# A change to a kernel

A Trainium2 kernel in raw Bass. Each change is traced through the code before it is run; then its result is given, and at the end why.

## The inputs

From the reference program:

~~~python
kernel_name = 'mk_prb_d4_jaxref_r8_6cdce6'
~~~

The reference program's inputs, by name, type and shape:

~~~text
L0_attn_x: float32 [2, 512, 256]
L0_attn_q_kernel: float32 [256, 256]
L0_attn_k_kernel: float32 [256, 64]
L0_attn_v_kernel: float32 [256, 64]
L0_attn_out_kernel: float32 [256, 256]
L0_ffn_router_w: float32 [256, 8]
L0_ffn_w1: float32 [8, 256, 512]
L0_ffn_v1: float32 [8, 256, 512]
L0_ffn_w2: float32 [8, 512, 256]
L1_attn_wq: float32 [256, 256]
L1_attn_bq: float32 [256]
L1_attn_wk: float32 [256, 256]
L1_attn_bk: float32 [256]
L1_attn_wv: float32 [256, 256]
L1_attn_bv: float32 [256]
L1_attn_wo: float32 [256, 256]
L1_attn_bo: float32 [256]
L1_ffn_SU_ug: float32 [256]
L1_ffn_SU_dp: float32 [1024]
L1_ffn_Wscale_ug: float32 [2048]
L1_ffn_Wscale_dp: float32 [256]
L1_ffn_W_up: float32 [1024, 256]
L1_ffn_W_gate: float32 [1024, 256]
L1_ffn_W_down: float32 [256, 1024]
L2_attn_Wq: float32 [256, 256]
L2_attn_bq: float32 [256]
L2_attn_Wk: float32 [256, 256]
L2_attn_bk: float32 [256]
L2_attn_Wv: float32 [256, 256]
L2_attn_bv: float32 [256]
L2_attn_Wo: float32 [256, 256]
L2_attn_bo: float32 [256]
L2_ffn_Wg: float32 [8, 256]
L2_ffn_W1: float32 [8, 128, 256]
L2_ffn_W2: float32 [8, 256, 128]
L2_ffn_W3: float32 [8, 128, 256]
L2_ffn_bias: float32 [8]
L3_attn_W_qkvz: float32 [256, 12288]
L3_attn_W_ba: float32 [256, 64]
L3_attn_conv_kernel: float32 [4, 1, 8192]
L3_attn_A_log: float32 [32]
L3_attn_dt_bias: float32 [32]
L3_attn_norm_weight: float32 [128]
L3_attn_W_out: float32 [4096, 256]
L3_ffn_lut: float32 [16]
L3_ffn_gate_idx: int32 [688, 256]
L3_ffn_up_idx: int32 [688, 256]
L3_ffn_down_idx: int32 [256, 688]
~~~

## The kernel

This version passes the check below. Parts that the changes do not touch are left out, as marked.

~~~python
from contextlib import ExitStack
import numpy as np
import concourse.bass as bass
from concourse import mybir
F32 = mybir.dt.float32
I32 = mybir.dt.int32
U32 = mybir.dt.uint32
ALU = mybir.AluOpType
ACT = mybir.ActivationFunctionType
AX = mybir.AxisListType
P = 128
B, T, C = 2, 512, 256
N = B * T
KC = C // P
TT = N // P
NH, HD = 16, 16
HP = 32
HG = P // HP
NG = NH // HG
BANK = 512
class Stage:
    stale = []
    def __init__(self, nc, name):
        self.nc, self.name, self.ctx, self.sem_ctx, self.sems = nc, name, ExitStack(), ExitStack(), []
# ... lines 25 to 39 left out
    def sem(self, name):
        self.sems.append(self.sem_ctx.enter_context(self.nc.semaphore(f"{self.name}_{name}")))
        return self.sems[-1]
def layer_norm(nc, name, ps, x, xn, mean_of, ident, ahead=None):
    with Stage(nc, name) as s:
# ... lines 45 to 51 left out
        ST = T // P
        with nc.Block() as block:
# ... lines 54 to 59 left out
            def _(pe):
# ... lines 61 to 72 left out
                for b in range(B):
                    pe.wait_ge(rstd_ready, b + 1)
                    for q in range(ST):
                        tt = b * ST + q
# ... lines 77 to 80 left out
            def _(dve):
# ... lines 82 to 92 left out
                for b in range(B):
                    dve.wait_ge(spread, b + 1)
                    dve.wait_ge(squared, KC * (b + 1))
                    for k in range(KC):
                        part = slice(b * T, (b + 1) * T)
                        dve.tensor_tensor(xn[:, k, part], xn[:, k, part], ps[:, 2 * B + b, :],
                                          ALU.mult).then_inc(normed, 1)
            @block.scalar
            def _(act):
                for b in range(B):
                    for k in range(KC):
                        act.wait_ge(centred, KC * b + k + 1)
                        part = slice(b * T, (b + 1) * T)
                        act.activation(square[:, k, part], xn[:, k, part],
# ... lines 107 to 113 left out
E_ALL = 8
TOP = 2
SLOT_TILES = 2 * N // P + E_ALL - 1
ROW = C + 4
class Look:
    def __init__(self, s, d, weights, first, entries, buf=None):
        self.weights, self.first, self.d = weights, first, d
        buf = buf or s.buf
        self.index_in = buf("index_in", [P, LOOKED], I32)
        self.table, self.entry = buf("table", [P, LUT]), buf("entry", [P, LUT])
        self.term = buf("term", [P, 2, LOOKED // 4])
        self.t_loaded, self.summed, self.term_ready = s.sem("t_loaded"), s.sem("summed"), s.sem("term_ready")
        self.units = 4 * entries
# ... lines 127 to 135 left out
    def unit(self, dve, n, done, e):
        q = n % 4
        part = slice(q * LOOKED // 4, (q + 1) * LOOKED // 4)
        dve.tensor_scalar(self.term[:, n % 2, :], self.index_in[:, part], self.entry[:, bass.ds(e, 1)],
                          self.table[:, bass.ds(e, 1)], ALU.is_equal, ALU.mult).then_inc(self.term_ready, 1)
        dve.wait_ge(self.term_ready, done + 1)
        dve.wait_ge(self.summed, done + 1)
# ... lines 143 to 153 stand in the diff
        self.strict, self.ones = s.buf("strict", [P, P]), s.buf("ones", [P, P])
        self.limit, self.segment = s.buf("limit", [P, E_ALL]), s.buf("segment", [P, E_ALL * TT])
        self.tile_no = s.buf("tile_no", [P, SLOT_TILES])
        self.choice, self.prob = s.buf("choice", [P, TT, E_ALL]), s.buf("prob", [P, TT, E_ALL])
        self.best, self.where = s.buf("best", [P, TT, 8]), s.buf("where", [P, TT, 8], U32)
        self.index, self.also = s.buf("index", [P, TT, 8]), s.buf("also", [P, TT, E_ALL])
        self.pick, self.part = s.buf("pick", [P, TOP, TT, E_ALL]), s.buf("part", [P, TOP, TT, E_ALL])
        self.taken = s.buf("taken", [P, TT, E_ALL])
        self.share, self.norm = s.buf("share", [P, TOP, TT]), s.buf("norm", [P, TT])
        self.count, self.upto = s.buf("count", [P, E_ALL, TT]), s.buf("upto", [P, E_ALL, TT])
        self.over, self.tiles = s.buf("over", [P, E_ALL, E_ALL]), s.buf("tiles", [P, E_ALL])
        self.ends, self.starts = s.buf("ends", [P, E_ALL]), s.buf("starts", [P, E_ALL])
        self.slot, self.slots_f = s.buf("slot", [P, TT, E_ALL]), s.buf("slots_f", [P, TOP, TT])
        self.slots = s.buf("slots", [P, TOP, TT], U32)
        self.past, self.of_tile = s.buf("past", [P, SLOT_TILES, E_ALL]), s.buf("of_tile", [P, SLOT_TILES])
        self.expert = s.buf("expert", [P, SLOT_TILES], I32)
        self.row = s.buf("row", [P, TOP, TT, ROW])
        (self.w_loaded, self.r_loaded, self.filled, self.logits_ready, self.r_step, self.prob_ready) = (
            s.sem("r_w_loaded"), s.sem("r_loaded"), s.sem("r_filled"), s.sem("logits_ready"), s.sem("r_step"),
            s.sem("prob_ready"))
        (self.ranks_ready, self.rows_psum, self.row_ready, self.scattered) = (
            s.sem("ranks_ready"), s.sem("rows_psum"), s.sem("row_ready"), whole.sem(name + "_scattered"))
        self.landed = whole.sem(name + "_landed")
# ... lines 177 to 181 left out
    def load_rest(self, sp):
        d = self.d
        sp.dma_start(self.order[:, :, :], d["order"]).then_inc(self.r_loaded, 16)
        sp.dma_start(self.strict[:, :], d["strict"]).then_inc(self.r_loaded, 16)
        sp.dma_start(self.ones[:, :], d["ones"]).then_inc(self.r_loaded, 16)
        sp.dma_start(self.limit[:, :], d["limit"]).then_inc(self.r_loaded, 16)
# ... lines 188 to 199 stand in the diff
        return 16 * (self.RESTS + self.by_sigmoid)
    def logits(self, pe, ps, bank, xn):
        pe.wait_ge(self.w_loaded, 16)
        for tt in range(TT):
            for k in range(KC):
                mm = pe.matmul(ps[:, bank, tt * E_ALL:(tt + 1) * E_ALL], xn[:, k, tt * P:(tt + 1) * P],
                               self.wr[:, k, :], start=k == 0, stop=k == KC - 1)
        mm.then_inc(self.logits_ready, 1)
    def turn_rows(self, pe, ps, bank, xn, ident, p):
        if p >= 2:
            pe.wait_ge(self.row_ready, p - 1)
        for tt in (2 * p, 2 * p + 1):
            for k in range(KC):
                at = tt % 2 * C + k * P
                mm = pe.transpose(ps[:, bank, at:at + P], xn[:, k, tt * P:(tt + 1) * P], ident[:, :])
        mm.then_inc(self.rows_psum, 1)
    def ranks(self, pe, ps, bank):
        pe.wait_ge(self.r_step, 8)
        pe.matmul(ps[:, bank, 64:128], self.strict[:, :], self.taken[:, :, :].rearrange("p t e -> p (t e)"),
                  start=True, stop=True)
        pe.matmul(ps[:, bank, 128:192], self.ones[:, :], self.taken[:, :, :].rearrange("p t e -> p (t e)"),
                  start=True, stop=True).then_inc(self.ranks_ready, 1)
    def weigh(self, act, ps, bank):
        if self.by_sigmoid:
# ... lines 224 to 229 left out
    def take_rows(self, act, ps, bank, p):
        act.wait_ge(self.rows_psum, p + 1)
        of = ps[:, bank, :].rearrange("p (t c) -> p t c", c=C)
        act.activation(self.row[:, :, 2 * p:2 * p + 2, 0:C], of.unsqueeze(1).broadcast_to([P, TOP, 2, C]),
                       ACT.Copy).then_inc(self.row_ready, 1)
    def choose(self, dve, ps, bank):
        step = self.r_step
        dve.wait_ge(self.r_loaded, self.loaded())
        dve.wait_ge(self.logits_ready, 1)
        logits = ps[:, bank, 0:TT * E_ALL].rearrange("p (t e) -> p t e", e=E_ALL)
        if self.by_sigmoid:
            dve.wait_ge(self.prob_ready, 1)
            dve.tensor_tensor(self.choice[:, :, :], self.prob[:, :, :],
                              self.bias[:, :].unsqueeze(1).broadcast_to([P, TT, E_ALL]), ALU.add).then_inc(step, 1)
# ... lines 244 to 246 left out
        for tt in range(TT):
            last = dve.max(self.best[:, tt, :], self.choice[:, tt, :])
        last.then_inc(step, 1)
        dve.wait_ge(step, 2)
        for tt in range(TT):
            last = dve.max_index(self.where[:, tt, :], self.best[:, tt, :], self.choice[:, tt, :])
        last.then_inc(step, 1)
        dve.wait_ge(step, 3)
        dve.tensor_tensor(self.also[:, :, :], self.choice[:, :, :],
                          self.best[:, :, 0:1].broadcast_to([P, TT, E_ALL]), ALU.subtract).then_inc(step, 1)
        dve.tensor_copy(self.index[:, :, :], self.where[:, :, :]).then_inc(step, 1)
        dve.wait_ge(step, 5)
        for k in range(TOP):
            dve.tensor_tensor(self.pick[:, k, :, :], self.order[:, :, :],
                              self.index[:, :, k:k + 1].broadcast_to([P, TT, E_ALL]), ALU.is_equal).then_inc(step, 1)
# ... lines 262 to 264 left out
    def share_out(self, dve):
# ... lines 266 to 268 left out
        dve.tensor_tensor(self.part[:, :, :, :], self.pick[:, :, :, :],
                          self.prob[:, :, :].unsqueeze(1).broadcast_to([P, TOP, TT, E_ALL]),
# ... lines 271 to 274 left out
        dve.tensor_tensor(self.norm[:, :], self.share[:, 0, :], self.share[:, 1, :], ALU.add).then_inc(step, 1)
        dve.wait_ge(step, 11)
        dve.reciprocal(self.norm[:, :], self.norm[:, :]).then_inc(step, 1)
        dve.wait_ge(step, 12)
        dve.tensor_tensor(self.row[:, :, :, C], self.share[:, :, :],
                          self.norm[:, :].unsqueeze(1).broadcast_to([P, TOP, TT]), ALU.mult).then_inc(step, 1)
    def place(self, dve, ps, bank):
# ... lines 282 to 290 left out
        dve.tensor_tensor(self.over[:, :, :], self.upto[:, :, TT - 1:TT].broadcast_to([P, E_ALL, E_ALL]),
                          self.limit[:, :].unsqueeze(1).broadcast_to([P, E_ALL, E_ALL]), ALU.is_gt).then_inc(step, 1)
# ... lines 293 to 301 left out
        dve.scalar_tensor_tensor(self.count[:, :, :], self.starts[:, :].unsqueeze(2).broadcast_to([P, E_ALL, TT]),
# ... lines 303 to 307 left out
        dve.tensor_tensor(self.part[:, :, :, :], self.pick[:, :, :, :],
                          self.slot[:, :, :].unsqueeze(1).broadcast_to([P, TOP, TT, E_ALL]),
# ... lines 310 to 313 left out
        dve.tensor_copy(self.slots[:, :, :], self.slots_f[:, :, :]).then_inc(step, 1)
        dve.tensor_tensor(self.past[:, :, :], self.tile_no[:, :].unsqueeze(2).broadcast_to([P, SLOT_TILES, E_ALL]),
                          self.ends[:, :].unsqueeze(1).broadcast_to([P, SLOT_TILES, E_ALL]),
# ... lines 317 to 319 left out
        dve.wait_ge(step, 27)
        dve.tensor_scalar(self.expert[:, :], self.of_tile[:, :], float(E_ALL - 1), None, ALU.min).then_inc(step, 1)
# ... lines 322 to 329 stand in the diff
                                    self.row[:, k, tt, :], None).then_inc(self.scattered, 16)
LUT = 16
WIDE = 688
WF = -(-WIDE // P)
# ... lines 334 to 341 stand in the diff
        E_ROW = 2 * KC * FF + FT * C
        arena = -(-nc.sbuf_base // 64) * 64
# ... lines 344 to 359 left out
        xs = at("xs", [P, XS, ROW], 129.25)
# ... lines 361 to 363 left out
        look = Look(s, d, looked_up, 0, LUT // 2, lambda name, shape, dtype=F32: at(
            name, shape, {"index_in": 96, "term": 113, "table": 149.5, "entry": 149.625}[name], dtype))
        q_loaded, k_loaded, o_loaded, filled = (
            s.sem("q_loaded"), s.sem("k_loaded"), s.sem("o_loaded"), s.sem("filled"))
# ... lines 368 to 379 left out
        xs_loaded = [s.sem(f"xs_loaded{v}") for v in range(XS)]
# ... lines 381 to 383 left out
        gt_psum, gt_ready, y_psum, y_ready, landed = (
            s.sem("gt_psum"), s.sem("gt_ready"), s.sem("y_psum"), s.sem("y_ready"), route.landed)
        total_loaded, total_psum, sums_added = s.sem("total_loaded"), s.sem("total_psum"), s.sem("sums_added")
        NT = 2 * B * NG
        ST = T // P
# ... lines 389 to 391 left out
        V_BANK, ROUTE_BANK, SWAP_BANK, MIXED_BANK = 3, 7, 4, 6
# ... lines 393 to 397 left out
        TILES = SLOT_TILES
# ... lines 399 to 411 left out
        with nc.Block() as block:
            @block.sync
            def _(sp):
# ... lines 415 to 425 left out
                PARTS = ((0, "f0_w1", KC), (KC * FF, "f0_w3", KC), (2 * KC * FF, "f0_w2", FT))
                def load_part(e, j):
                    first, name, parts = PARTS[j]
                    sp.dma_start(w[:, e, first:first + KC * FF].rearrange("p (k n) -> p k n", n=KC * FF // parts),
                                 d[name][e, :, :].rearrange("(k p) n -> p k n", p=P)).then_inc(w_loaded[e], 16)
                def load_rows(i):
                    if i >= XS:
                        sp.wait_ge(landed, 16 * (i - XS + 1))
                    sp.dma_start(xs[:, i % XS, :], route.rows[i * P:(i + 1) * P, :]).then_inc(xs_loaded[i % XS], 16)
# ... lines 435 to 438 left out
                sp.wait_ge(route.scattered, 16 * TOP * TT)
# ... lines 440 to 450 left out
                sp.wait_ge(landed, 16 * TILES)
# ... lines 452 to 456 left out
            def _(pe):
# ... lines 458 to 494 left out
                def scores(gr):
# ... lines 496 to 502 left out
                    for j in range(HG):
                        rows = slice(j * HP, (j + 1) * HP)
                        pe.matmul(ps[:, score_bank[HG * gr + j], :], qk[rows, i, 1, st * P:(st + 1) * P],
                                  qk[rows, i, 0, :], start=True, stop=True).then_inc(score_ready, 1)
# ... lines 507 to 527 left out
                def turn_x(i):
                    pe.wait_ge(xs_loaded[i % XS], 16 * (i // XS + 1))
# ... lines 530 to 561 left out
                def down(i, e):
# ... lines 563 to 565 left out
                    else:
                        pe.wait_ge(y_ready, i - 1)
# ... lines 568 to 636 left out
                pe.wait_ge(gated_ready, TILES)
# ... lines 638 to 645 left out
            def _(act):
                def take_std(r):
                    act.wait_ge(rms_ready, r + 1)
                    if r == 0:
                        act.wait_ge(filled, 2)
# ... lines 651 to 689 left out
                def take_y(i):
# ... lines 691 to 693 left out
                    act.activation(y[:, i % 2, :], ps[:, Y + i % 2, 0:C], ACT.Copy,
                                   scale=xs[:, i % XS, C:C + 1]).then_inc(y_ready, 1)
# ... lines 696 to 706 left out
            def _(pool):
# ... lines 708 to 733 left out
                for tt in range(TT):
                    pool.wait_ge(probs_used, HG * (4 + 3 * tt))
                    route.scatter(pool, tt)
                for i in range(TILES):
                    pool.wait_ge(y_ready, i + 1)
# ... lines 739 to 744 left out
            def _(dve):
                dve.memset(eps[:, :], 1e-6).then_inc(filled, 1)
                dve.memset(values[:, :, :], 1.0).then_inc(filled, 1)
                look.clear(dve)
                route.choose(dve, ps, ROUTE_BANK)
                dve.wait_ge(filled, 2)
                dve.wait_ge(v_ready, 1)
                for b in range(B):
                    for g in range(NG):
                        first = (b * NG + g) * ST
# ... lines 755 to 819 left out
                for i in range(TILES):
# ... lines 821 to 823 left out
                    while units * (TILES - LOOK_FROM) < look.units * (i + 1 - LOOK_FROM):
                        look.unit(dve, units, units, units // 4)
                        units += 1
                for b in range(B):
                    for m in range(KC):
# ... lines 829 to 835 stand in the diff
        wv, wo = s.buf("wv", [P, KC, C]), s.buf("wo", [P, NG, C])
        bq, bk, bo = s.buf("bq", [P, NG]), s.buf("bk", [P, NG]), s.buf("bo", [P, KC])
# ... lines 838 to 840 left out
        sums_of, ident, floor = s.buf("sums_of", [P, P]), s.buf("ident", [P, P]), s.buf("floor", [P, P])
        above = s.buf("above", [P, P])
        qk_loaded, v_loaded, loaded = s.sem("qk_loaded"), s.sem("v_loaded"), s.sem("loaded")
        def load(sp):
# ... lines 845 to 848 left out
            for to, of in ((floor, "floor"), (ident, "ident"), (above, "above")):
# ... lines 850 to 855 left out
        norm(load)
# ... lines 857 to 874 left out
        ST = T // P
# ... lines 876 to 878 left out
        SETS, RING = 3, 6
        Q_BANK, K_BANK = 6, 7
        TOP_ROW = HD + 2
        def pair(n):
# ... lines 883 to 885 left out
        with nc.Block() as block:
# ... lines 887 to 892 left out
            def _(pe):
# ... lines 894 to 911 left out
                def project_v(t):
# ... lines 913 to 915 left out
                    for half in range(2):
                        tt = 2 * t + half
# ... lines 918 to 922 left out
                def row_scores(u):
# ... lines 924 to 929 left out
                    for n in (2 * u, 2 * u + 1):
                        for c in range(2):
                            j = n % 2 * 2 + c
                            rows = slice(j * HP, (j + 1) * HP)
# ... lines 934 to 946 left out
                def scores(u):
# ... lines 948 to 957 left out
                    for n in (2 * u, 2 * u + 1):
                        for c in range(2):
                            j = n % 2 * 2 + c
                            rows = slice(j * HP, (j + 1) * HP)
# ... lines 962 to 1104 left out
            def _(dve):
# ... lines 1106 to 1108 left out
                def row_top(n):
                    i, qt, half = pair(n)
# ... lines 1111 to 1115 left out
                    dve.tensor_tensor(own, own, above[:, :].unsqueeze(1).broadcast_to([P, 2, P]),
# ... lines 1117 to 1128 left out
                for n in range(ALL_UNITS):
                    i, kt, half = pair(n)
                    dve.wait_ge(score_psum, n + 1)
                    at = ps[:, banks(ALL_UNITS + n), 0:P]
                    dve.tensor_tensor(at, at, floor[:, :].unsqueeze(1).broadcast_to([P, 2, P]),
# ... lines 1134 to 1142 left out
                for b in range(B):
                    for m in range(KC):
                        dve.wait_ge(out_psum, b * KC + m + 1)
# ... lines 1146 to 1156 stand in the diff
        def load(sp):
            route.load_first(sp)
            sp.dma_start(w[:, :, :, :], d["a2_w"].rearrange("q (k p) n -> p q k n", p=P)).then_inc(loaded, 16)
            sp.dma_start(bias[:, :, :], d["a2_bias"]).then_inc(loaded, 16)
# ... lines 1161 to 1166 stand in the diff
        val = s.buf("val", [P, KC * B, T])
        total = s.buf("total", [P, KC * B, T])
        XS, DEEP = 6, 3
# ... lines 1170 to 1176 stand in the diff
            s.sem("phi_ready"), s.sem("val_ready"), s.sem("kv_ready"), s.sem("total_ready"),
            s.sem("ctx_ready"), s.sem("out_ready"), s.sem("added"))
        xs_loaded = [s.sem(f"xs_loaded{v}") for v in range(XS)]
# ... lines 1180 to 1187 stand in the diff
        RING, ROW_BANK, ROUTE_BANK = 5, 5, 7
        OUT_BANK = (0, 1, 5, 6)
        XT, H, GT, Y = (2, 3), (4, 7), (0, 1), (5, 6)
        TILES = SLOT_TILES
        def tile(t):
            return KINDS[t // (KC * B)], t // B % KC, t % B
        with nc.Block() as block:
            @block.sync
            def _(sp):
# ... lines 1197 to 1199 left out
                            "e p n -> p e n")).then_inc(e_loaded, 16)
                sp.dma_start(w_down[:, :, :], d["f2_w2"].rearrange("e p n -> p e n")).then_inc(e_loaded, 16)
# ... lines 1202 to 1224 stand in the diff
                    if t >= RING:
                        done = t - RING + 1
                        pe.wait_ge(relu_ready, min(done, 2 * KC * B))
                        if done > 2 * KC * B:
                            pe.wait_ge(val_ready, done - 2 * KC * B)
                    for k in range(KC):
# ... lines 1231 to 1238 stand in the diff
                    if b:
                        pe.wait_ge(route.row_ready, TT // 2)
# ... lines 1241 to 1245 left out
                def turn_x(i):
                    pe.wait_ge(xs_loaded[i % XS], 16 * (i // XS + 1))
                    if i >= 2:
                        pe.wait_ge(xt_ready, i - 1)
                    for k in range(KC):
                        mm = pe.transpose(ps[:, XT[i % 2], k * P:(k + 1) * P], xs[:, i % XS, k * P:(k + 1) * P],
                                          ident[:, :])
                    mm.then_inc(xt_psum, 1)
                def up(i, e):
# ... lines 1255 to 1259 left out
                    for k in range(KC):
                        mm = pe.matmul(ps[:, H[i % 2], 0:2 * FF], xt[:, i % DEEP, k, :], w_up[:, bass.ds(e, 1), k, :],
                                       start=k == 0, stop=k == KC - 1)
                    mm.then_inc(h_psum, 1)
                def turn_gated(i):
# ... lines 1265 to 1269 left out
                    pe.transpose(ps[:, GT[i % 2], 0:P], gated[:, i % DEEP, :], ident[:, :]).then_inc(gt_psum, 1)
                def down(i, e):
# ... lines 1272 to 1274 left out
                    else:
                        pe.wait_ge(y_ready, i - 1)
                    pe.matmul(ps[:, Y[i % 2], 0:C], gt[:, i % DEEP, :], w_down[:, bass.ds(e, 1), :],
# ... lines 1278 to 1290 left out
                for i in range(-1, TILES + 1):
                    if i + 1 < TILES:
                        expert[i + 1] = expert_of(i + 1)
                        up(i + 1, expert[i + 1])
                    if 2 <= i + 3 < TILES:
                        turn_x(i + 3)
                    if 0 <= i < TILES:
# ... lines 1298 to 1300 left out
                def turn_sums(b):
                    for m in range(KC):
                        for q in range(TT // B):
                            tt = b * TT // B + q
                            pe.wait_ge(both_added, tt // 2 + 1)
                            mm = pe.transpose(ps[:, XT[m] if b == 0 else H[m], q * P:(q + 1) * P],
                                              got[:, 0, tt, m * P:(m + 1) * P], ident[:, :])
                        mm.then_inc(sum_psum, 1)
                pe.wait_ge(xt_ready, TILES)
                turn_sums(0)
                pe.wait_ge(gated_ready, TILES)
                turn_sums(1)
            @block.scalar
            def _(act):
                route.weigh(act, ps, ROUTE_BANK)
# ... lines 1316 to 1338 left out
                    if i >= 2:
                        act.wait_ge(gated_ready, i - 1)
                    act.activation(act_h[:, i % 2, :], ps[:, H[i % 2], 0:FF], ACT.Silu).then_inc(silu_ready, 1)
# ... lines 1342 to 1348 stand in the diff
                take_x(1)
                for i in range(-1, TILES + 1):
                    if i + 1 < TILES:
                        silu(i + 1)
                    if 2 <= i + 3 < TILES:
                        take_x(i + 3)
                    if 0 <= i - 1:
                        take_y(i - 1)
            @block.gpsimd
# ... lines 1358 to 1369 stand in the diff
                route.choose(dve, ps, ROUTE_BANK)
                route.share_out(dve)
                route.place(dve, ps, ROUTE_BANK)
# ... lines 1373 to 1379 left out
                dve.wait_ge(filled, 1)
# ... lines 1381 to 1414 left out
                for i in range(TILES + 1):
                    if i < TILES:
                        gate(i)
# ... lines 1418 to 1424 stand in the diff
                    if pair % 2:
                        b = pair // 2
# ... lines 1427 to 1431 left out
class HadamardWeights:
    INTER = 1024
    def __init__(self, s, d):
        FT = self.INTER // P
        self.d = d
        self.gate, self.up = s.buf("w_gate", [P, KC, self.INTER]), s.buf("w_up", [P, KC, self.INTER])
        self.raw, self.mid = s.buf("w_raw", [P, FT, C]), s.buf("w_mid", [P, FT, C])
        self.had = s.buf("had", [P, P])
        self.su_ug, self.su_dp = s.buf("su_ug", [P, KC]), s.buf("su_dp", [P, FT])
        self.sc_up, self.sc_gate, self.sc_dp = (
            s.buf("sc_up", [P, FT]), s.buf("sc_gate", [P, FT]), s.buf("sc_dp", [P, KC]))
        self.small, self.w_loaded, self.down_loaded = s.sem("small"), s.sem("w_loaded"), s.sem("down_loaded")
        self.w_step = s.sem("w_step")
    def load(self, sp):
        d = self.d
        for to, of in ((self.su_ug, "f1_su_ug"), (self.had, "hadamard"), (self.su_dp, "f1_su_dp"),
                       (self.sc_up, "f1_sc_up"), (self.sc_gate, "f1_sc_gate"), (self.sc_dp, "f1_sc_dp")):
            sp.dma_start(to[:, :], d[of]).then_inc(self.small, 16)
        sp.dma_start(self.raw[:, :, :], d["f1_w_down"].rearrange("(f p) n -> p f n", p=P)).then_inc(self.down_loaded, 16)
        for to, of in ((self.gate, "f1_w_gate"), (self.up, "f1_w_up")):
# ... lines 1452 to 1454 left out
        for n, (of, to) in enumerate(((self.raw, self.mid), (self.mid, self.raw), (self.raw, self.mid))):
# ... lines 1456 to 1462 left out
def hadamard_layer(nc, s, ps, d, x, xn, looked_up, weights):
    INTER = 1024
    FT = INTER // P
# ... lines 1466 to 1470 left out
    signed, mixed = s.buf("signed", [P, KC, N]), s.buf("mixed", [P, KC, N])
    xh = s.buf("xh", [P, KC, N])
    act_h, gated = s.buf("act_h", [P, 2, T]), s.buf("gated", [P, 4, T])
    look = Look(s, d, looked_up, LUT // 2, LUT // 2)
# ... lines 1475 to 1479 left out
    TILES = FT * B
    with nc.Block() as block:
# ... lines 1482 to 1537 left out
        def _(dve):
# ... lines 1539 to 1557 left out
            for b in range(B):
                dve.wait_ge(down_done, TILES - B + b + 1)
# ... lines 1560 to 1563 left out
KH, VPK = 16, 2
VH = KH * VPK
TAPS = 4
CH = T // P
PR = B * VPK
def delta_and_looked_up(nc, ps, d, x, xn, norm, looked_up):
# ... lines 1570 to 1575 left out
    SB = 16
    NB = P // SB
# ... lines 1578 to 1581 left out
    t_dram = nc.dram_tensor("a3_t_dram", (2, P, 2, PR, SB), F32).ap()
    g_dram = nc.dram_tensor("a3_g_dram", (TT * VH, P), F32).ap()
    with Stage(nc, "a3") as s:
# ... lines 1585 to 1587 left out
        ident, upto, strict, floor = (s.buf(n, [P, P]) for n in ("ident", "upto", "strict", "floor"))
# ... lines 1589 to 1634 left out
        sums, var, rstd = s.buf("sums", [P, PR]), s.buf("var", [P, PR]), s.buf("rstd", [P, PR])
# ... lines 1636 to 1642 left out
        (filled,) = sems("filled")
# ... lines 1644 to 1686 left out
        def gate(kind, w, r):
            tt, vh = r // VPK * CH + w % CH, w // CH * VPK + r % VPK
# ... lines 1689 to 1708 left out
        with nc.Block() as block:
            @block.sync
            def _(sp):
                def load_gates(w):
# ... lines 1713 to 1716 left out
                    rows = g_dram.rearrange("(b c n) t -> c b n t", b=B, c=CH)[c, :, VPK * h:VPK * (h + 1), :]
                    sp.dma_start(gc_rows[:, w % 2, :, :].rearrange("p (b v) t -> p b v t", b=B),
                                 rows.partition_broadcast(P)).then_inc(gc_loaded[w % 2], 16)
# ... lines 1720 to 1737 left out
                def gather(w):
                    sp.wait_ge(sub_done, w + 1)
                    rows = t_dram[w % 2].rearrange("(b j) k r c -> b j k r c", b=NB)
# ... lines 1741 to 1784 left out
            def _(pe):
# ... lines 1786 to 1793 left out
                def project_z(g, n, to):
                    if n == 0:
                        pe.wait_ge(wz_loaded, 16 * g + 16)
                    for i in range(2):
                        tt = 2 * n + i
# ... lines 1799 to 1821 left out
                def make_scores(w):
                    before = parts_of(w - 3)
                    if before:
                        wait_part(pe, before[len(before) // 2 * 2 - 1])
# ... lines 1826 to 1978 left out
                def f_raise(t):
                    f, b, rows = f_tile(t)
# ... lines 1981 to 1997 left out
                def f_lower(t):
                    f, b, rows = f_tile(t)
# ... lines 2000 to 2098 left out
            def _(act):
# ... lines 2100 to 2157 left out
                def square(w):
# ... lines 2159 to 2161 left out
                    for r in range(PR):
                        act.activation(sq[:, r, :], xf[:, r, :], ACT.Square,
                                       accum_out=sums[:, r:r + 1]).then_inc(sq_ready, 1)
# ... lines 2165 to 2169 left out
                def f_silu(t):
                    f, b, rows = f_tile(t)
# ... lines 2172 to 2258 left out
            def _(pool):
                pool.memset(half[:, :], -0.5).then_inc(filled, 1)
                pool.wait_ge(filled, 1)
# ... lines 2262 to 2274 left out
                def substitute(w):
# ... lines 2276 to 2279 left out
                    rows = l16[:, w % 2, :].rearrange("p (j i) -> p j i", j=SB)
# ... lines 2281 to 2303 left out
            def _(dve):
                def convolve(g, i, j):
                    mt = order(g)[i]
                    tap = taps[:, g, mt * TAPS + j:mt * TAPS + j + 1]
                    rows, to = raw[:, mt, :, j:j + T], qkv[:, g % 2, mt, :, :]
                    if j == 0:
# ... lines 2310 to 2312 left out
                        dve.tensor_scalar(to, rows, tap, None, ALU.mult).then_inc(conv_step, 1)
# ... lines 2314 to 2396 left out
                def reduce(w):
# ... lines 2398 to 2400 left out
                    dve.tensor_scalar(var[:, :], sums[:, :], 1.0 / P, 1e-6, ALU.mult, ALU.add).then_inc(var_ready, 1)
# ... lines 2402 to 2407 left out
                def f_mul(t):
                    f, b, rows = f_tile(t)
# ... lines 2410 to 2413 left out
                    dve.tensor_tensor(f_gated[t % 4][0:rows, :], act_h[t % 2][0:rows, :],
                                      ps[0:rows, f_bank(t, 1), :], ALU.mult).then_inc(gated_ready, 1)
# ... lines 2416 to 2528 left out
def _heads_padded(w, copies=1):
    k = w.shape[0]
    out = np.zeros((k, w.shape[1] // HD * copies, HP), np.float32)
    out[:, :, :HD] = np.repeat(w.reshape(k, -1, HD), copies, axis=1)
    return np.ascontiguousarray(out.reshape(k, -1))
def _blocks(m):
    return m.reshape(-1, P, m.shape[1]).transpose(1, 0, 2).reshape(P, -1)
def _row_ends(tokens):
    ends = np.zeros(tokens.shape + (ROW - C - 1,), np.int32)
    ends[..., 0] = tokens
    return ends.view(np.float32)
def _constants():
    f = np.float32
    half = HD // 2
    frac = np.arange(0, HD, 2, dtype=f) / f(HD)
    inv = (f(1.0) / (f(10000.0) ** frac)).astype(f)
    ang = np.arange(T, dtype=f)[:, None] * inv[None, :]
    rope = np.zeros((P, 2, T), f)
    turn = np.zeros((P, P), f)
    sums_of = np.zeros((P, P), f)
# ... lines 2549 to 2563 left out
    slope, place = np.zeros((P, NG), f), np.zeros((P, T), f)
    for p in range(HD, P, HP):
        slope[p] = f(HD ** 0.5) * slopes[p // HP::HG]
        place[p] = np.arange(T) - T // 2
        place[p + 2] = -1.0
    return {
# ... lines 2570 to 2573 left out
        "ident": np.eye(P, dtype=f), "hadamard": had,
        "entry": np.tile(np.arange(LUT, dtype=f), (P, 1)),
        "slope": slope, "place": place,
        "ident32": np.tile(np.eye(HP, dtype=f), (P // HP, 1)),
        "ident16": np.tile(np.eye(HP // 2, dtype=f).reshape(1, -1), (HP, 1)),
        "side": np.repeat(np.tile(np.repeat(np.eye(2, dtype=f), HP // 2, axis=0), (P // HP, 1))[:, :, None],
                          HP // 2, axis=2),
        "above": np.where(np.tril(np.ones((P, P), bool)), f(0), f(-1e30)).astype(f),
        "order": np.tile(np.arange(E_ALL, dtype=f), (P, TT, 1)),
# ... lines 2583 to 2590 stand in the diff
    a["x_t"] = i["L0_attn_x"].reshape(N, C).T
    a["a0_wq"] = _heads_padded(i["L0_attn_q_kernel"])
    a["a0_wk"] = _heads_padded(i["L0_attn_k_kernel"], HG)
    a["a0_wv"] = i["L0_attn_v_kernel"]
    a["a0_wo"] = _heads_padded(i["L0_attn_out_kernel"].T).T
    def columns(v):
        return v.reshape(-1, P).T
# ... lines 2598 to 2604 left out
    a["a2_w"] = np.stack([i["L2_attn_W" + c].T for c in "qkv"])
    a["a2_bias"] = np.stack([columns(i["L2_attn_b" + c]) for c in "qkv"], axis=1)
# ... lines 2607 to 2617 left out
    down = np.zeros((WF * P, C), np.int32)
    down[:WIDE] = i["L3_ffn_down_idx"].T
    a["f3_index"] = np.concatenate(
        [_blocks(i["L3_ffn_gate_idx"].T), _blocks(i["L3_ffn_up_idx"].T), _blocks(down)], axis=1)
    a["f3_lut"] = i["L3_ffn_lut"]
    a["a3_w"] = i["L3_attn_W_qkvz"].reshape(C, KH, 6 * P).transpose(1, 0, 2)
    a["a3_wo"] = i["L3_attn_W_out"].reshape(KH, VPK * P, C)
    a["a3_w_ba"] = i["L3_attn_W_ba"].reshape(C, KH, 2, VPK).transpose(0, 2, 1, 3).reshape(C, 2 * VH)
    taps = i["L3_attn_conv_kernel"].reshape(TAPS, -1)
    q_taps, k_taps = (t.reshape(TAPS, KH, 1, P) for t in (taps[:, :KH * P], taps[:, KH * P:2 * KH * P]))
    by_head = np.concatenate([q_taps, k_taps, taps[:, 2 * KH * P:].reshape(TAPS, KH, VPK, P)], axis=2)
    a["a3_taps"] = by_head.transpose(3, 1, 2, 0).reshape(P, KH, 4 * TAPS)
# ... lines 2630 to 2633 left out
def build(nc, d, stages=ALL):
    with Stage(nc, "all") as s:
        x, xn, mean_of = s.buf("x", [P, KC, N]), s.buf("xn", [P, KC, N]), s.buf("mean_of", [P, P])
        ident = s.buf("ident", [P, P])
        looked_up = s.buf("looked_up", [P, LOOKED])
        ps = s.ctx.enter_context(nc.psum_tensor("ps", [P, 8, BANK], F32))
        arrived = s.sem("arrived")
        with nc.Block() as block:
            @block.sync
            def _(sp):
                sp.dma_start(x[:, :, :], d["x_t"].rearrange("(k p) t -> p k t", p=P)).then_inc(arrived, 16)
                sp.dma_start(mean_of[:, :], d["mean_of"]).then_inc(arrived, 16)
                sp.dma_start(ident[:, :], d["ident"]).then_inc(arrived, 16)
                sp.wait_ge(arrived, 48)
# ... lines 2648 to 2654 stand in the diff
            with Stage(nc, "f1") as h:
                weights = HadamardWeights(h, d)
# ... lines 2657 to 2663 stand in the diff
    import concourse.bacc as bacc
    from concourse.bass_utils import run_bass_kernel_spmd
    nc = bacc.Bacc("TRN2", target_bir_lowering=False, num_devices=1)
    arrays = _arrays({k: np.asarray(v) for k, v in inputs.items()})
    d = {k: nc.dram_tensor(f"in_{k}", v.shape, mybir.dt.from_np(v.dtype), kind="ExternalInput").ap()
         for k, v in arrays.items()}
    d["out_t"] = nc.dram_tensor("out_t", (C, N), F32, kind="ExternalOutput").ap()
    build(nc, d)
    r = run_bass_kernel_spmd(nc, [{f"in_{k}": v for k, v in arrays.items()}], core_ids=[0])
    return np.ascontiguousarray(r.results[0]["out_t"].T).reshape(B, T, C)
~~~

## The check

Each version is built for the chip and then run in the instruction-level simulator with its race detector on. The run must end, and the outputs must be finite and agree with the reference within bounds. A version can fail by a data race, a semaphore race, a deadlock, NaN or inf, wrong values, a read of memory that it has not written, or a refusal by the build. The simulator fills memory that was never written with NaN and refuses most reads of bytes that still belong to an earlier tile.

## Change 1, to the kernel above

~~~diff
--- before.py
+++ after.py
@@ -143,11 +143,11 @@
         dve.tensor_tensor(self.weights[:, part], self.weights[:, part], self.term[:, n % 2, :],
                           ALU.add).then_inc(self.summed, 1)
 class Routing:
-    def __init__(self, nc, s, whole, d, name, by_sigmoid, rows=None):
-        self.name, self.d, self.by_sigmoid = name, d, by_sigmoid
-        self.taken_over = rows is not None
-        self.rows = rows if self.taken_over else nc.dram_tensor(name + "_rows", (SLOT_TILES * P, ROW), F32).ap()
-        self.sums = None if self.taken_over else nc.dram_tensor(name + "_sums", (N + P, C), F32).ap()
+    def __init__(self, nc, s, whole, d, name, by_sigmoid, apart):
+        self.name, self.d, self.by_sigmoid, self.apart = name, d, by_sigmoid, apart
+        self.places = TOP * N if apart else N
+        self.rows = nc.dram_tensor(name + "_rows", (SLOT_TILES * P, ROW), F32).ap()
+        self.sums = nc.dram_tensor(name + "_sums", (self.places + (SLOT_TILES if apart else 1) * P, C), F32).ap()
         self.wr = s.buf("wr", [P, KC, E_ALL])
         self.bias = s.buf("expert_bias", [P, E_ALL])
         self.order = s.buf("order", [P, TT, E_ALL])
@@ -188,12 +188,15 @@
         sp.dma_start(self.segment[:, :], d["segment"]).then_inc(self.r_loaded, 16)
         sp.dma_start(self.tile_no[:, :], d["tile_no"]).then_inc(self.r_loaded, 16)
         for k in range(TOP):
-            sp.dma_start(self.row[:, k, :, C + 1:], d["token"]).then_inc(self.r_loaded, 16)
+            sp.dma_start(self.row[:, k, :, C + 1:], d["token"][k if self.apart else 0]).then_inc(self.r_loaded, 16)
         if self.by_sigmoid:
             sp.dma_start(self.bias[:, :], d[self.name + "_bias"].partition_broadcast(P)).then_inc(self.r_loaded, 16)
     def fill(self, sp):
-        sp.dma_start(self.rows.rearrange("(i p) w -> p i w", p=P),
-                     self.d["blank"].unsqueeze(1).broadcast_to([P, SLOT_TILES, ROW])).then_inc(self.filled, 16)
+        rows = self.rows.rearrange("(i p) w -> p i w", p=P)
+        if self.apart:
+            sp.dma_start(rows, self.d["blank_apart"]).then_inc(self.filled, 16)
+            return
+        sp.dma_start(rows, self.d["blank"].unsqueeze(1).broadcast_to([P, SLOT_TILES, ROW])).then_inc(self.filled, 16)
         sp.dma_start(self.sums.rearrange("(i p) w -> p i w", p=P),
                      self.d["blank"][:, 0:C].unsqueeze(1).broadcast_to([P, N // P + 1, C])).then_inc(self.filled, 16)
     def loaded(self):
@@ -322,8 +325,7 @@
     def scatter(self, pool, tt):
         if tt == 0:
             pool.wait_ge(self.row_ready, TT // 2)
-            if not self.taken_over:
-                pool.wait_ge(self.filled, 2 * 16)
+            pool.wait_ge(self.filled, 16 if self.apart else 2 * 16)
             pool.wait_ge(self.r_step, self.SLOTS)
         for k in range(TOP):
             pool.indirect_dma_start(self.rows, bass.IndirectOffsetOnAxis(self.slots[:, k, tt:tt + 1], 0),
@@ -334,8 +336,7 @@
 LOOKED = 2 * KC * WIDE + WF * C
 def rope_and_experts(nc, whole, ps, d, x, xn, ident, looked_up):
     with Stage(nc, "a0") as s:
-        route = Routing(nc, s, whole, d, "f0", False)
-        rows = route.rows
+        route = Routing(nc, s, whole, d, "f0", False, False)
         FF = 512
         FT = FF // P
         XS = 4
@@ -829,7 +830,6 @@
                         dve.wait_ge(total_psum, b * KC + m + 1)
                         to = x[:, m, b * T:(b + 1) * T]
                         dve.tensor_tensor(to, to, ps[:, b * KC + m, :], ALU.add).then_inc(sums_added, 1)
-    return rows
 def alibi_attention(nc, ps, d, x, xn, norm, then):
     with Stage(nc, "a1") as s:
         wq, wk = s.buf("wq", [P, KC, NG * P]), s.buf("wk", [P, KC, NG * P])
@@ -1146,11 +1146,11 @@
                         part = x[:, m, b * T:(b + 1) * T]
                         dve.scalar_tensor_tensor(part, ps[:, b * KC + m, :], bo[:, m:m + 1], part,
                                                  ALU.add, ALU.add).then_inc(added, 1)
-def linear_and_experts(nc, whole, ps, d, x, xn, ident, norm, rows):
+def linear_and_experts(nc, whole, ps, d, x, xn, ident, norm):
     with Stage(nc, "a2") as s:
         w = s.buf("w", [P, 3, KC, C])
         wo, bias, bo = s.buf("wo", [P, KC, C]), s.buf("bias", [P, 3, KC]), s.buf("bo", [P, KC])
-        route = Routing(nc, s, whole, d, "f2", True, rows)
+        route = Routing(nc, s, whole, d, "f2", True, True)
         FF = 128
         w_up, w_down = s.buf("w_up", [P, E_ALL, KC, 2 * FF]), s.buf("w_down", [P, E_ALL, C])
         loaded, e_loaded = s.sem("loaded"), s.sem("e_loaded")
@@ -1161,6 +1161,7 @@
             route.load_rest(sp)
             sp.dma_start(wo[:, :, :], d["a2_wo"].rearrange("(k p) n -> p k n", p=P)).then_inc(loaded, 16)
             sp.dma_start(bo[:, :], d["a2_bo"]).then_inc(loaded, 16)
+            route.fill(sp)
         norm(load)
         ones = s.buf("scan_ones", [P, T])
         expo, relu = s.buf("expo", [P, 2 * KC * B, T]), s.buf("relu", [P, 2 * KC * B, T])
@@ -1170,7 +1171,6 @@
         xs, xt = s.buf("xs", [P, XS, ROW]), s.buf("xt", [P, DEEP, KC, P])
         act_h, gated, gt = s.buf("act_h", [P, 2, FF]), s.buf("gated", [P, DEEP, FF]), s.buf("gt", [P, DEEP, P])
         y, got = s.buf("y", [P, 4, C]), s.buf("got", [P, TOP, TT, C])
-        y_dram = nc.dram_tensor("f2_y", (SLOT_TILES * P, C), F32).ap()
         filled, proj_ready, exp_ready, relu_ready = (
             s.sem("filled"), s.sem("proj_ready"), s.sem("exp_ready"), s.sem("relu_ready"))
         phi_ready, val_ready, kv_ready, total_ready, ctx_ready, out_ready, added = (
@@ -1180,8 +1180,8 @@
         xt_psum, xt_ready, h_psum, silu_ready, gated_ready, gt_psum, gt_ready, y_psum, y_ready = (
             s.sem("xt_psum"), s.sem("xt_ready"), s.sem("h_psum"), s.sem("silu_ready"), s.sem("gated_ready"),
             s.sem("gt_psum"), s.sem("gt_ready"), s.sem("y_psum"), s.sem("y_ready"))
-        y_stored = [s.sem(f"y_stored{v}") for v in range(4)]
-        got_loaded = [whole.sem(f"f2_got_loaded{pair}") for pair in range(TT // 2)]
+        y_put = [whole.sem(f"f2_y_put{v}") for v in range(4)]
+        got_loaded = [s.sem(f"got_loaded{pair}") for pair in range(TT // 2)]
         both_added, sum_psum, sums_added = s.sem("both_added"), s.sem("sum_psum"), s.sem("sums_added")
         KINDS = (1, 2, 0)
         NT = 3 * KC * B
@@ -1202,23 +1202,25 @@
                 Stage.clear_stale(sp)
                 def load_rows(i):
                     if i >= XS:
-                        sp.wait_ge(y_ready, i - XS + 1)
+                        before = i - XS
+                        sp.wait_ge(y_put[before % 4], 16 * (before // 4 + 1))
                     sp.dma_start(xs[:, i % XS, :], route.rows[i * P:(i + 1) * P, :]).then_inc(xs_loaded[i % XS], 16)
-                def store(i):
-                    sp.wait_ge(y_ready, i + 1)
-                    sp.dma_start(y_dram[i * P:(i + 1) * P, :], y[:, i % 4, :]).then_inc(y_stored[i % 4], 16)
                 sp.wait_ge(route.scattered, 16 * TOP * TT)
-                for i in range(XS):
+                for i in range(TILES):
                     load_rows(i)
-                for i in range(TILES):
-                    store(i)
-                    if i + XS < TILES:
-                        load_rows(i + XS)
+                for v in range(4):
+                    sp.wait_ge(y_put[v], 16 * ((TILES - 1 - v) // 4 + 1))
+                for pair in range(TT // 2):
+                    for k in range(TOP):
+                        first = k * N + 2 * pair * P
+                        sp.dma_start(got[:, k, 2 * pair:2 * pair + 2, :], route.sums[first:first + 2 * P, :].rearrange(
+                            "(t p) c -> p t c", p=P)).then_inc(got_loaded[pair], 16)
             @block.tensor
             def _(pe):
                 route.logits(pe, ps, ROUTE_BANK, xn)
                 for p in range(TT // 2):
                     route.turn_rows(pe, ps, ROW_BANK + p % 2, xn, ident, p)
+                route.ranks(pe, ps, ROUTE_BANK)
                 pe.wait_ge(loaded, 4 * 16)
                 for t in range(NT):
                     kind, m, b = tile(t)
@@ -1231,8 +1233,6 @@
                         mm = pe.matmul(ps[:, t % RING, :], w[:, kind, k, m * P:(m + 1) * P],
                                        xn[:, k, b * T:(b + 1) * T], start=k == 0, stop=k == KC - 1)
                     mm.then_inc(proj_ready, 1)
-                    if t == 3:
-                        route.ranks(pe, ps, ROUTE_BANK)
                 def put_out(b, m):
                     pe.wait_ge(val_ready, KC * B)
                     pe.wait_ge(relu_ready, 2 * KC * B)
@@ -1342,7 +1342,7 @@
                 def take_y(i):
                     act.wait_ge(y_psum, i + 1)
                     if i >= 4:
-                        act.wait_ge(y_stored[i % 4], 16 * (i // 4))
+                        act.wait_ge(y_put[i % 4], 16 * (i // 4))
                     act.activation(y[:, i % 4, :], ps[:, Y[i % 2], 0:C], ACT.Copy,
                                    scale=xs[:, i % XS, C:C + 1]).then_inc(y_ready, 1)
                 take_x(0)
@@ -1358,12 +1358,11 @@
             def _(pool):
                 for tt in range(TT):
                     route.scatter(pool, tt)
-                for v in range(4):
-                    pool.wait_ge(y_stored[v], 16 * ((TILES - 1 - v) // 4 + 1))
-                for tt in range(TT):
-                    for k in range(TOP):
-                        pool.indirect_dma_start(got[:, k, tt, :], None, y_dram, bass.IndirectOffsetOnAxis(
-                            route.slots[:, k, tt:tt + 1], 0)).then_inc(got_loaded[tt // 2], 16)
+                for i in range(TILES):
+                    pool.wait_ge(y_ready, i + 1)
+                    pool.indirect_dma_start(
+                        route.sums, bass.IndirectOffsetOnAxis(xs[:, i % XS, C + 1:C + 2].bitcast(U32), 0),
+                        y[:, i % 4, :], None).then_inc(y_put[i % 4], 16)
             @block.vector
             def _(dve):
                 dve.memset(ones[:, :], 1.0).then_inc(filled, 1)
@@ -1418,7 +1417,7 @@
                     if i >= 1:
                         take_gated(i - 1)
                 for pair in range(TT // 2):
-                    dve.wait_ge(got_loaded[pair], 16 * TOP * 2)
+                    dve.wait_ge(got_loaded[pair], 16 * TOP)
                     of = slice(2 * pair, 2 * pair + 2)
                     dve.tensor_tensor(got[:, 0, of, :], got[:, 0, of, :], got[:, 1, of, :],
                                       ALU.add).then_inc(both_added, 1)
@@ -2583,8 +2582,10 @@
         "limit": np.tile(np.where(np.arange(E_ALL) > 0, P * np.arange(E_ALL), -1).astype(f), (P, 1)),
         "segment": np.tile((np.arange(E_ALL * TT) % TT > 0).astype(f), (P, 1)),
         "tile_no": np.tile(np.arange(SLOT_TILES, dtype=f), (P, 1)),
-        "token": _row_ends(np.arange(N).reshape(TT, P).T),
+        "token": np.stack([_row_ends(k * N + np.arange(N).reshape(TT, P).T) for k in range(TOP)]),
         "blank": np.concatenate([np.zeros((P, C + 1), f), _row_ends(N + np.arange(P))], axis=1),
+        "blank_apart": np.concatenate([np.zeros((P, SLOT_TILES, C + 1), f), _row_ends(
+            TOP * N + np.arange(SLOT_TILES * P).reshape(SLOT_TILES, P).T)], axis=2),
     }
 def _arrays(i):
     a = _constants()
@@ -2648,7 +2649,7 @@
         if "n0" in stages:
             layer_norm(nc, "n0", ps, x, xn, mean_of, ident)
         if "a0" in stages:
-            rows = rope_and_experts(nc, s, ps, d, x, xn, ident, looked_up)
+            rope_and_experts(nc, s, ps, d, x, xn, ident, looked_up)
         def norm(name):
             return lambda ahead: layer_norm(nc, name, ps, x, xn, mean_of, ident, ahead)
         if "a1" in stages:
@@ -2657,7 +2658,7 @@
                 alibi_attention(nc, ps, d, x, xn, norm("n1"), weights)
                 hadamard_layer(nc, h, ps, d, x, xn, looked_up, weights)
         if "a2" in stages:
-            linear_and_experts(nc, s, ps, d, x, xn, ident, norm("n2"), rows)
+            linear_and_experts(nc, s, ps, d, x, xn, ident, norm("n2"))
         if "a3" in stages:
             delta_and_looked_up(nc, ps, d, x, xn, norm("n3"), looked_up)
 def kernel(**inputs):
~~~

### Trace

1. Hunks in order.
- `Routing.__init__`: `rows`/`taken_over` give way to `apart`. `rows` and `sums` are now always fresh DRAM tensors. `places` is 2048 if apart, else 1024.
- `load_rest`: token source is `d["token"][k]` or `[0]`. `fill`: an apart branch with one DMA from `blank_apart`.
- `scatter`: waits `filled` at 16 or 32.
- a0: passes `False`, and no longer keeps or returns `rows`.
- a2: passes `True`, calls `route.fill(sp)` in `load`, drops `y_dram` and `y_stored`, and adds `y_put[4]` on `whole`. `got_loaded` moves to `s`.
- a2 sync: `load_rows` waits `y_put`; stores go; reads of `sums` into `got` come in.
- a2 tensor: `ranks` moves ahead of the projections.
- a2 scalar: `take_y` waits `y_put`. a2 pool: scatters `y` into `sums`. a2 vector: waits 32 per pair.
- Constants `token` (now 4-D) and `blank_apart`; callers lose `rows`.

2. Shapes. ROW=260, SLOT_TILES=16+7=23. `_row_ends` adds 260-256-1=3 columns. `token` is [2,128,8,3], so `[k]` gives [128,8,3], matching `self.row[:, k, :, C + 1:]`. The integer index on a DRAM access pattern has the form of `t_dram[w % 2]`. `blank_apart` is [128,23,257]+[128,23,3]=[128,23,260], matching `rows` seen as "p i w". `sums` has 2048+23*128=4992 rows. The largest blank place is 2048+2943=4991, inside.

3. a0. Does it keep its data? Its tokens are `k=0`, values 0..1023 for both k, as before. `sums` has (1024+128) rows and `fill` covers N//P+1=9 blocks. `filled` reaches 32 by two DMAs and `scatter` waits 32. The removed name `rows` was printed only as the return value; the inner `rows` are local slices. Whether a left-out a0 line reads it cannot be seen.

4. a2 initial rows. Who writes `f2_rows` before it is read? `fill` writes all 23*128 rows, adding 16 to `filled`. `scatter` at tt=0 waits `16 if self.apart`, so the full count of that single DMA has arrived before any overwrite. `loaded()` counts `r_loaded`, a different semaphore. The `pe.wait_ge(loaded, 4 * 16)` count is still w, bias, wo, bo. The sync reads of rows wait `scattered` >= 16*2*8=256, which is all sixteen scatters.

5. Places. Slot rows carry k*1024+tt*128+p, each once, since each (k, token) goes to one slot. Slots untouched by a token keep a blank place that is unique across all 23 tiles. The indices within one scatter and across scatters are therefore disjoint, which answers the Trainium skill's DMA page on repeated scatter indices. Is `sums[0:2048]` fully written without an initial fill? Each of the 2048 (k, token) pairs lands once, and plain scatters read nothing there. Unfilled blank places are written but never read. `y` for a blank slot is zero input times scale 0, finite.

6. Overlapping scatters. Up to four `y` scatters can be in flight with nothing between them. Their destination rows are disjoint, and `route.scatter` already issues sixteen unordered scatters of the same form into `rows`, with disjoint slots. No shared byte means no conflict here.

7. Semaphore `y_put`. Tile i increments `y_put[i % 4]`. Can i and i+4 be in flight together? Scatter 4 waits `y_ready` 5, which needs `take_y(4)`, which waits `y_put[0]` >= 16*(4//4)=16. So tile 0 has landed fully. Middle: `take_y(11)` waits `y_put[3]` >= 32, tiles 3 and 7. Last: `take_y(22)` waits `y_put[2]` >= 80, tiles 2,6,10,14,18. One DMA per semaphore is in flight, so no count is filled by mixed parts.

8. Reuse of `xs`. `load_rows(6)` waits `y_put[0]` >= 16: scatter 0 has read both `y` and its index in `xs[:,0]`. `load_rows(12)`: before=6, `y_put[2]` >= 32, tiles 2 and 6. `load_rows(22)`: before=16, `y_put[0]` >= 80, tiles 0,4,8,12,16. The scatter follows `y_ready`, which follows the scale read and, through `y_psum`, the tensor engine's read. Pool sees the loaded index through the chain xs_loaded, PE, `y_psum`, ACT, `y_ready`.

9. Could the stronger wait lock? PE trip i wants `turn_x(i+3)`, hence row i+3, hence scatter i-3. Take i=3: row 6 needs scatter 0. `take_y(0)` is in ACT trip 1, after `take_x(4)` from PE trip 1. `down(0)` sits in left-out lines 1298-1300; the old code needed `y_ready` 1 for the same load, so `down(0)` precedes it. Only the pool step is added, and pool scatter 0 waits nothing beyond `y_ready` 1 and its finished routing scatters. Middle and late trips have the same distance. No cycle.

10. Final reads. Waits are v=0: 22//4+1=6, v=1: 21//4+1=6, v=2: 20//4+1=6, v=3: 19//4+1=5, total 23. They cover every scatter before the first `sums` read. Pair 3, k=1 reads rows 1024+768=1792 to 2048, as tokens (t p), matching `got[:,1,6:8,:]`. Each pair gets two DMAs, 32, and the vector engine waits 16*TOP=32, the full total. `got_loaded` is now raised by sync DMAs; its stage semaphore is treated like `xs_loaded`.

11. Moved `ranks`. It waits `r_step` 8 before any projection. Who raises it? `choose`, needing `r_loaded`, `logits_ready` and `prob_ready`, the last from `route.weigh`, first on ACT. None needs a projection. The preceding `turn_rows(3)` waits `row_ready` 2, and stood ahead of the projections before too. The vector engine runs `choose`, `share_out`, `place` in order, and `place` meets `ranks_ready` earlier than before.

12. Bank 7 under `ranks`. `weigh` reads logits there; `choose` in the sigmoid form waits `prob_ready` before advancing `step`, so `r_step` 8 implies that read is done. `start=True` clears bits only, and the logits group is finished. Projections use banks 0-4 and row turns 5-6. Bank 7 returns as `H[1]` only after rows are scattered, thus after `place` read its ranks.

13. Legality and space. The scatter uses an SBUF source and U32 index view, on gpsimd, as the a0 scatter into `route.sums` does. SBUF gains no buffer. Semaphores: four `y_put` replace four `y_stored`, so the total is equal.

14. Weighing. The riskiest access is the read of `sums` that was never filled. It is closed by unique `token` places plus `sp.wait_ge(y_put[v], ...)` over all 23 tiles. The slot reuse closes by `sp.wait_ge(y_put[before % 4], ...)`. No fault found; residual doubt lies in left-out lines. The forecast is a pass.

Verdict before the run: it passes the check (chance of passing: 90 in 100).

### Result

The version passed the check. It also gave the right result on a Trainium2 chip.

## Why change 1 passed

A near version failed with a data race:

~~~text
RaceCondition: Single-core race (core 0)
WRITE(f2_sums) without proper synchronization with prior op WRITE(f2_sums) that updates all_f2_y_put2 to 16, but this WRITE only waited on all_f2_y_put2 >= 0 since its last clear or decrement (48 increments before that are not counted). Both are SDMA packets (numbered per (queue, engine) ring, over the whole run, in the order their producers registered them): prior is packet #57 on SWDGE queue 0 (qPoolDynamic) engine 6; current is packet #58 on SWDGE queue 0 (qPoolDynamic) engine 6: same ring (engine 6), but no packet from #57 up to (not including) #58 carries DMB or WB, and a bit on the later [cut]
[cut]
~~~

From that version to this one (the hunks that bear on the fault; one other is left out):

~~~diff
--- before.py
+++ after.py
@@ -148,5 +148,5 @@
         self.places = TOP * N if apart else N
         self.rows = nc.dram_tensor(name + "_rows", (SLOT_TILES * P, ROW), F32).ap()
-        self.sums = nc.dram_tensor(name + "_sums", (self.places + P, C), F32).ap()
+        self.sums = nc.dram_tensor(name + "_sums", (self.places + (SLOT_TILES if apart else 1) * P, C), F32).ap()
         self.wr = s.buf("wr", [P, KC, E_ALL])
         self.bias = s.buf("expert_bias", [P, E_ALL])
@@ -193,10 +193,11 @@
             sp.dma_start(self.bias[:, :], d[self.name + "_bias"].partition_broadcast(P)).then_inc(self.r_loaded, 16)
     def fill(self, sp):
-        blank = self.d["blank"][1 if self.apart else 0]
-        sp.dma_start(self.rows.rearrange("(i p) w -> p i w", p=P),
-                     blank.unsqueeze(1).broadcast_to([P, SLOT_TILES, ROW])).then_inc(self.filled, 16)
-        if not self.apart:
-            sp.dma_start(self.sums.rearrange("(i p) w -> p i w", p=P),
-                         blank[:, 0:C].unsqueeze(1).broadcast_to([P, N // P + 1, C])).then_inc(self.filled, 16)
+        rows = self.rows.rearrange("(i p) w -> p i w", p=P)
+        if self.apart:
+            sp.dma_start(rows, self.d["blank_apart"]).then_inc(self.filled, 16)
+            return
+        sp.dma_start(rows, self.d["blank"].unsqueeze(1).broadcast_to([P, SLOT_TILES, ROW])).then_inc(self.filled, 16)
+        sp.dma_start(self.sums.rearrange("(i p) w -> p i w", p=P),
+                     self.d["blank"][:, 0:C].unsqueeze(1).broadcast_to([P, N // P + 1, C])).then_inc(self.filled, 16)
     def loaded(self):
         return 16 * (self.RESTS + self.by_sigmoid)
~~~

The weak place is the Pool loop: it issues one scatter of `y` into `route.sums` per tile and waits only `y_ready` between them. `take_y` with `y_put[i % 4]` orders tile i+4 after tile i, but nothing orders tiles i and i+1, so their destination rows must differ.

Real rows differ through `k * N + np.arange(N)`. Padding rows differ because "blank_apart" gives `TOP * N + np.arange(SLOT_TILES * P)`, places 2048 to 4991, one per slot. `self.sums` has 2048 + 23*128 = 4992 rows to hold them, and `fill` loads that table.

The near version gave every tile the same 128 padding places from 2048, in a `sums` with only `self.places + P` rows. Its message reports two writes of `f2_sums` by adjacent packets on one ring; the prior raises `all_f2_y_put2` to 16, which is tile 2's scatter. The other is likely tile 3's. The rule comes from the message and from the Trainium skill's DMA page: one ring does not order two writes, and a wait on the completion semaphore does. Disjoint rows need no order.

The final reads of `sums` touch only rows 0 to 2047, after all 23 scatters have landed.

The trace in hindsight. Steps 5 and 6 decided it: padding places unique across all 23 tiles, and up to four scatters in flight with disjoint rows. That is exactly what the near version lacked. Step 14 ranked the unfilled `sums` read as riskiest and gave unique `token` places; the near run puts the weight on the padding places, which step 5 had covered. 

Step 9 rested partly on left-out lines around `down(0)`, and step 3 on unseen a0 lines; the passing run settles both for the check, and the chip run gave the right result.

To carry over. When scatters from successive tiles may be in flight together, check that every destination row, padding rows included, is unique across the tiles, or that a completion wait stands between those that share one.
